# A change to a kernel

A Trainium2 kernel in raw Bass. Each change is traced through the code before it is run; then its result is given, and at the end why.

## The inputs

From the reference program:

~~~python
kernel_name = 'mk_decoder_preln_d1_seqx_r8_9f9217'
~~~

The reference program's inputs, by name, type and shape:

~~~text
x: float32 [128, 64, 128]
ctx_1024: float32 [128, 64, 128]
mask_Bx1xSxS2_bf0: bool [128, 1, 64, 64]
L0_attn_qkv_w: float32 [384, 128]
L0_attn_qkv_b: float32 [384]
L0_attn_out_w: float32 [128, 128]
L0_attn_out_b: float32 [128]
L0_xattn_wq_w: float32 [128, 128]
L0_xattn_wq_b: float32 [128]
L0_xattn_wk_w: float32 [128, 128]
L0_xattn_wk_b: float32 [128]
L0_xattn_wv_w: float32 [128, 128]
L0_xattn_wv_b: float32 [128]
L0_xattn_wo_w: float32 [128, 128]
L0_xattn_wo_b: float32 [128]
L0_xattn_ln_g: float32 [128]
L0_xattn_ln_b: float32 [128]
L0_ffn_centroids: float32 [8, 128]
L0_ffn_ln_g: float32 [8, 128]
L0_ffn_ln_b: float32 [8, 128]
L0_ffn_w1: float32 [8, 512, 128]
L0_ffn_b1: float32 [8, 512]
L0_ffn_w2: float32 [8, 128, 512]
L0_ffn_b2: float32 [8, 128]
~~~

## The kernel

This version passes the check below. Parts that the changes do not touch are left out, as marked.

~~~python
from contextlib import ExitStack
import numpy as np
import concourse.bass as bass
from concourse import mybir
FP32 = mybir.dt.float32
F32R = mybir.dt.float32r
BF16 = mybir.dt.bfloat16
I32 = mybir.dt.int32
U32 = mybir.dt.uint32
ALU = mybir.AluOpType
ACT = mybir.ActivationFunctionType
AX = mybir.AxisListType
P = 128
D = 128
H, HD = 16, 8
SQ = 64
J = 2
TG = J * P
E, F = 8, 512
FC = F // P
# ... lines 21 to 24 left out
C_M, C_V, C_RS, C_A, C_R, C_C, C_AL, C_ID = range(D, D + 8)
# ... lines 26 to 28 left out
    def at(self, n, name):
        if isinstance(n, int):
            n = min(n, self.total - 1)
        return n * len(self.names) + (self.names.index(name) + 1)
    def done(self, name):
        assert self.names[self.next] == name, (self.names[self.next], name)
        self.next = (self.next + 1) % len(self.names)
        return self.sem, 1
# ... lines 37 to 42 left out
    def done(self, name):
        return self.piece[name].done(name)
# ... lines 45 to 49 left out
        self.par = c % 2
# ... lines 51 to 54 left out
class Block:
# ... lines 56 to 63 left out
    def on(self, k):
        return Block(self.c + k, self.it, self.step)
# ... lines 66 to 70 left out
        if alone or eng.engine in (mybir.EngineType.Pool, mybir.EngineType.SP):
# ... lines 72 to 74 left out
def wait(eng, steps, n, name, alone=False):
    if isinstance(steps, Stage):
        steps = steps.piece[name]
    wait_for(eng, steps.sem, steps.at(n, name), alone)
def wait_dma(eng, sems, g, count=1):
    wait_for(eng, sems[g.par], (g.half + 1) * (16 * count))
def decoder_kernel(nc, x, ctx, mask, wself, wcross, bcol, brow, cent, w1t, lngb, b1c, w2t, b2r,
# ... lines 82 to 84 left out
    NT = T // P
# ... lines 86 to 92 stand in the diff
    c_rows = ctx.rearrange("b s d -> (b s) d")
# ... lines 94 to 97 left out
    with es:
# ... lines 99 to 106 left out
        wcx = sb("wcx", [P, 4 * D + E])
        wc = wcx[:, 0:4 * D].rearrange("p (i d) -> p i d", i=4)
        WOX = wcx[:, 3 * D:4 * D + E]
        bc = sb("bc", [P, 6])
        br = sb("br", [P, 6, D])
        BO, BO2, LNG, LNB = (br[:, i, :] for i in range(4))
        gc = sb("gc", [P, 2 * E])
# ... lines 114 to 116 left out
        orow = sb("orow", [P, 2 * D + 3 * E])
        kr = orow[:, 2 * D:2 * D + 3 * E]
        woT = sb("woT", [P, P])
# ... lines 120 to 125 left out
        identf = cf[:, o:o + P]
# ... lines 127 to 149 left out
        ones_b = sb("ones_b", [P, P], BF16)
        bkv = sb("bkv", [P, 2 * D], BF16)
        bo = sb("bo", [P, 2 * D + 3 * E], BF16)
# ... lines 153 to 157 left out
        mean_m = sb("mean_m", [P, P])
        bvx = sb("bvx", [P, P])
        w1 = sb("w1", [P, E, F])
        w2 = sb("w2", [P, E, FC, D])
        gb = sb("gb", [P, 2, E])
        b1 = sb("b1", [P, E, FC])
        b2 = sb("b2", [P, E, D])
# ... lines 165 to 168 left out
        xT = two("xT", [P, TG])
# ... lines 170 to 176 left out
        mt = two("mt", [P, J, 2, 4, 4], BF16)
# ... lines 178 to 180 left out
        on = two("on", [P, J, 2, 8, HD])
# ... lines 182 to 185 left out
        x1 = two("x1", [P, J, D])
        xn1 = two("xn1", [P, J, D + 3 * E])
        xT1 = two("xT1", [P, TG])
        q2 = two("q2", [P, TG])
        kv2 = two("kv2", [P, J, 2, D])
        mt2 = two("mt2", [P, 2, J, SQ])
        av = two("av", [P, TG])
        y1 = two("y1", [P, J, D + 3 * E])
# ... lines 194 to 215 left out
        cnt = sb("cnt", [P, E])
# ... lines 217 to 240 left out
        pri = sb("pri", [P, E], I32)
# ... lines 242 to 244 left out
        xh = two("xh", [P, D])
        bs = [sb(f"bs{i}", [P, D]) for i in range(RB)]
        xhT = two("xhT", [P, P])
        w1b = two("w1b", [P, F])
        hT = two("hT", [P, FC, P])
        yb = two("yb", [P, D])
        yo = [sb(f"yo{i}", [P, D]) for i in range(4)]
        quad = es.enter_context(nc.psum_tensor("quad", [P, 4, 512], FP32))
# ... lines 253 to 262 stand in the diff
        pe_s = stage_steps("pe_scores_for_max", "s0 s1 s2 s3 | m")
        pe_a = stage_steps("pe_attention", "s0 s1 s2 s3 | p0 | p1")
        pe_t = stage_steps("pe_cross", "cT | out | KV | xT | gram | Q2 | A | o2")
# ... lines 266 to 268 left out
        ac_a = stage_steps("act_exp", "e0 | e1")
        ac_t = stage_steps("act_cross", "cT | kv | n | xT | Q2 | A | s0 s1")
# ... lines 271 to 275 left out
        dv_t = stage_steps("dve_cross", "x1 | b0 b1 a0 a1 | mt | y1")
        dv_r = stage_steps("dve_route", "w0 w1 | b0 b1 a0 a1 | ab | af | g | i0 i1 | f | o | al | rk | tot | pr | sl | si")
# ... lines 278 to 299 left out
        s_part = sem("setup_output_bias")
        s_kv = sem("setup_key_value_bias")
# ... lines 302 to 305 left out
        s_pads = sem("pad_rows_known")
# ... lines 307 to 314 left out
        ffn = {k: Steps(sem(f"ffn_{k}"), k, NBLK) for k in
# ... lines 316 to 318 left out
        def wait_b(eng, kind, n):
            wait(eng, ffn[kind], n, kind)
# ... lines 321 to 323 left out
            wait_for(eng, d_o[b.c % 4], b.quarter * 16)
# ... lines 325 to 331 stand in the diff
        def rounds(one, count, early=None):
# ... lines 333 to 336 left out
        BANK = {
# ... lines 338 to 356 left out
            "values_keys0": bank[5],
            "values_keys1": bank[6],
# ... lines 359 to 374 stand in the diff
        @block.sync
        def _(sp):
            i1 = 4 * SQ + D + P
            def late_loads(i):
                if i == 0:
                    for dst, src in ((cf[:, i1:cf.shape[1]], consts[:, i1:cf.shape[1]]), (nqf[:, :], negq),
                                     (nkf[:, :], negk)):
                        sp.dma_start(dst, src).then_inc(d_const, 16)
# ... lines 383 to 454 left out
        def _(pe):
# ... lines 456 to 461 left out
            BEFORE = {
# ... lines 463 to 488 left out
                "values": [(dv_t, "y1", -4), (dv_s, "x", -2), (ac_t, "Q2", -4), (ac_t, "xT", -4),
# ... lines 490 to 505 stand in the diff
            }
            setup = {"bank": None}
            def free(g, use):
                if (use, g.n - NG) in DRAIN:
                    stage, name, n = DRAIN[use, g.n - NG]
                    wait(pe, stage, NG + n, name)
                    return
                if setup["bank"] is not None and BANK[use] is setup["bank"]:
                    pe.wait_ge(s_part, 1)
# ... lines 515 to 517 left out
            def constants():
                pe.wait_ge(d_bias, 16 * N_BIAS)
                pe.wait_ge(s_masks, 1)
                to = SETUP
# ... lines 522 to 598 left out
            def weighted(g, h_):
# ... lines 600 to 603 left out
                to = BANK["weighted"].rearrange("p (j a r q) -> p j a r q", j=J, a=2, r=4)
# ... lines 605 to 611 left out
            def ctx_turned(g):
# ... lines 613 to 618 left out
                for j in range(J):
                    last = tr(BANK["ctx_turned"][:, j * P:(j + 1) * P], cin[g.par][:, j, :], identf)
# ... lines 621 to 630 stand in the diff
                    mm(at("projected", g)[:, 0:J * D], ones_b[:, :], bo[:, 0:D].unsqueeze(1).broadcast_to((P, J, D)),
                       start=True, stop=False)
                wait(pe, dv_a, g.n, "tr")
# ... lines 634 to 638 left out
            def x1_turned(g):
                wait(pe, ac_t, g.n, "n")
# ... lines 641 to 656 stand in the diff
                    mm(BANK["cross_keys_values"], ones_b[:, :], bkv[:, :].unsqueeze(1).broadcast_to((P, J, 2 * D)),
# ... lines 658 to 663 left out
            def cross_queries(g):
# ... lines 665 to 671 stand in the diff
                free(g, "values_keys0")
# ... lines 673 to 682 left out
            def attended(g):
# ... lines 684 to 693 left out
                last.then_inc(*pe_t.done("A"))
# ... lines 695 to 712 stand in the diff
                wait(pe, dv_r, g.n, "o")
                free(g, "ranks")
# ... lines 715 to 739 left out
            def expert(b):
                if b.c == NB1:
                    pe.wait_ge(s_tab, 2)
                return nc.tensor.value_load(bti[0:1, 0, bass.ds(b.n, 1)], min_val=0, max_val=E - 1)
            def transposed(b):
                if b.c == 0:
                    wait(pe, ac_a, NG - 1, "e0")
                wait_b(pe, "dve_xh", b.n)
                tr(XT[b.c % 2][:, 0:P], xh[b.c % 2][:, :], identf).then_inc(*ffn["pe_xT"].done("pe_xT"))
            def hidden(b):
                u = b.c % 2
                if b.c == 0:
                    wait(pe, ac_a, NG - 1, "e1")
                if b.c == 1:
                    wait(pe, ac_t, NG - 3, "A")
                    wait(pe, dv_a, NG - 1, "ot")
                    wait(pe, dv_t, NG - 1, "mt")
                if b.c < 2:
                    wait_b(pe, "act_w1", b.n)
                wait_b(pe, "act_xT", b.n)
                for c in range(FC):
                    last = mm(HT[u][c // 2][:, (c % 2) * P:(c % 2 + 1) * P], w1b[u][:, c * P:(c + 1) * P],
                              xhT[u][:, :], start=True, stop=True)
                last.then_inc(*ffn["pe_h"].done("pe_h"))
# ... lines 764 to 778 stand in the diff
            g28, g29, g30, g31 = (Group(NG - k) for k in (4, 3, 2, 1))
# ... lines 780 to 788 stand in the diff
            transposed(Block(2))
            for c in range(1, NBLK + 1):
# ... lines 791 to 793 left out
                if c < NBLK:
                    e1 = expert(Block(c))
# ... lines 796 to 819 stand in the diff
            act, cp = nc.scalar.activation, nc.scalar.copy
# ... lines 821 to 862 left out
            def max_high(g):
# ... lines 864 to 867 left out
                act(mt[g.par][:, :, 0, :, :], mx[g.par][:, :, :].rearrange("p r (j i) -> p j r i", i=4), ACT.Copy,
                    scale=-1.0).then_inc(*ac_f.done("hi"))
# ... lines 870 to 887 left out
            def norm_x1(g):
                wait(ac, pe_t, g.n - 2, "xT")
                wait(ac, dv_t, g.n - 2, "y1")
                wait(ac, po_t, g.n, "mr")
                for j in range(J):
                    last = act(xn1[g.par][:, j, 0:D], x1[g.par][:, j, :], ACT.Identity, scale=rs["T"][g.par][:, j:j + 1],
                               bias=mr[g.par][:, j:j + 1])
                last.then_inc(*ac_t.done("n"))
            def x1_turned(g):
# ... lines 897 to 908 stand in the diff
                wait(ac, pe_t, g.n, "A")
                cp(av[g.par][:, :], at("attended", g)[:, 0:TG]).then_inc(*ac_t.done("A"))
            def squares(g):
                wait(ac, po_t, g.n - 2, "eps2")
                wait(ac, dv_t, g.n, "y1")
# ... lines 914 to 916 left out
            def token_ids(g):
# ... lines 918 to 920 left out
                cp(pay[g.par][:, :, C_ID].bitcast(I32), tok_i[:, g.n * J:(g.n + 1) * J]).then_inc(*ac_r.done("id"))
            def exp_affinity(g):
                wait(ac, dv_r, g.n - 2, "al")
                wait(ac, po_r, g.n, "z")
                act(ea[g.par][:, :], zn[g.par][:, :], ACT.Exp, scale=-1.0).then_inc(*ac_r.done("ea"))
                wait(ac, ac_r, g.n, "ea")
                act(ea1[g.par][:, :], ea[g.par][:, :], ACT.Copy, bias=1.0).then_inc(*ac_r.done("al1"))
                wait(ac, po_r, g.n, "mr")
                act(pay[g.par][:, :, C_C], pay[g.par][:, :, C_C], ACT.Copy, scale=-1.0).then_inc(*ac_r.done("neg"))
            def turned(b, e):
                wait_b(ac, "pe_xT", b.n)
                act(xhT[b.c % 2][:, :], XT[b.c % 2][:, 0:P], ACT.Identity, scale=gb[:, 0, bass.ds(e, 1)],
                    bias=gb[:, 1, bass.ds(e, 1)]).then_inc(*ffn["act_xT"].done("act_xT"))
            def relu(b, e):
                u = b.c % 2
                wait_b(ac, "pe_h", b.n)
                for c in range(2):
                    last = act(hT[u][:, c, :], HT[u][0][:, c * P:(c + 1) * P], ACT.Relu,
                               bias=b1[:, bass.ds(e, 1), c])
                last.then_inc(*ffn["act_relu"].done("act_relu"))
# ... lines 941 to 948 left out
            def base(b):
# ... lines 950 to 952 left out
                act(bs[q][:, :], rb[q][:, 0:D], ACT.Identity, scale=rb[q][:, C_R:C_R + 1],
                    bias=rb[q][:, C_C:C_C + 1]).then_inc(*ffn["act_base"].done("act_base"))
            def first_two(b):
                ac.wait_ge(d_late, 16 * N_LATE)
                ac.wait_ge(d_weights, 16 * N_WEIGHTS)
                ac.wait_ge(s_tab, 1)
# ... lines 959 to 966 stand in the diff
                stage(g, 5, attended)
# ... lines 968 to 989 left out
            g28, g29, g30, g31 = (Group(NG - k) for k in (4, 3, 2, 1))
            def step(b, e0, last):
# ... lines 992 to 994 left out
                if e2 is not None:
                    stage_w1(b.on(2), e2)
                    turned(b.on(2), e2)
                return e2
# ... lines 999 to 1034 stand in the diff
            v = nc.vector
            def stats(stage, g, src, dst, key, b, a):
                for j in range(J):
                    v.bn_stats(stat[key][g.par][:, j, :], src(j)).then_inc(*stage.done(f"{b}{j}"))
# ... lines 1039 to 1041 left out
            def identities():
# ... lines 1043 to 1054 left out
                for h_ in range(2):
                    at = slice(64 * h_, 64 * h_ + 64)
                    last = v.tensor_copy(ii[at, :, :], identf[at, at].unsqueeze(1).broadcast_to((64, 2, SQ)))
                last.then_inc(s_zero, 1)
            def picks():
                v.memset(pick[64:128, :, :, :], 0.0).then_inc(s_zero, 1)
                dv.wait_ge(s_zero, 5)
                for b in range(2):
                    at = slice(64 + 32 * b, 96 + 32 * b)
# ... lines 1064 to 1068 left out
                for c in range(2):
                    at = slice(64 * c, 64 * c + 64)
                    v.tensor_copy(headmask64[at, :], headmask[at, 64 * c:64 * c + 64])
                dv.wait_ge(s_pool, 2)
                for k in range(2):
                    v.memset(ohb[k][:, J, :], 0.0)
                    v.memset(xn1[k][:, :, D:D + 3 * E], 0.0)
# ... lines 1076 to 1092 stand in the diff
                dv.wait_ge(done, at + 6)
# ... lines 1094 to 1101 stand in the diff
                v.tensor_reduce(row_mean[:, 1:2], BO2, AX.X, ALU.add).then_inc(s_mean, 1)
# ... lines 1103 to 1106 left out
                v.tensor_scalar(row_mean[:, :], row_mean[:, :], -1.0 / D, None, ALU.mult).then_inc(s_mean, 1)
                v.memset(kd[:, E:2 * E], 0.0)
                v.tensor_tensor(cT, cT, from_[:, 2 * D:2 * D + E], ALU.subtract).then_inc(s_gain, 1)
# ... lines 1110 to 1112 left out
                v.tensor_scalar(orow[:, D:2 * D], BO2, row_mean[:, 1:2], None, ALU.add).then_inc(s_part, 1)
                v.tensor_scalar(ln_c[:, 0:1], ln_c[:, 0:1], row_mean[:, 1:2], None, ALU.add)
                dv.wait_ge(s_gain, 1)
                v.tensor_scalar(kd[:, 2 * E:3 * E], cT, ln_c[:, 2:3], None, ALU.mult)
# ... lines 1117 to 1126 stand in the diff
                stats(dv_l, g, lambda j: xin[g.par][:, j, :], lambda j: mv["L"][g.par][:, j, :], "L", "b", "a")
# ... lines 1128 to 1185 left out
            def x1_sum(g):
                wait_dma(dv, d_xr, g)
                wait(dv, dv_r, g.n - 2, "w1")
                wait(dv, dv_t, g.n - 2, "a1")
                wait(dv, pe_t, g.n, "out")
                v.tensor_tensor(x1[g.par][:, :, :].rearrange("p j d -> p (j d)"), at("projected", g)[:, 0:TG],
                                xr[g.par][:, :, :].rearrange("p j d -> p (j d)"), ALU.add
                                ).then_inc(*dv_t.done("x1"))
            def stats_x1(g):
                wait(dv, dv_t, g.n, "x1")
                wait(dv, po_t, g.n - 2, "mr")
                stats(dv_t, g, lambda j: x1[g.par][:, j, :], lambda j: mv["T"][g.par][:, j, :], "T", "b", "a")
            def own_head(g):
                wait(dv, pe_t, g.n - 2, "A")
                wait(dv, pe_t, g.n, "gram")
                v.tensor_tensor(mt2[g.par][:, :, :, :],
                                side[:, 1:1 + 2, 0:J * SQ].rearrange("p b (j d) -> p b j d", d=SQ),
                                headmask64[:, :].unsqueeze(1).unsqueeze(1).broadcast_to((P, 2, J, SQ)), ALU.mult
                                ).then_inc(*dv_t.done("mt"))
            def y_sum(g):
# ... lines 1206 to 1208 left out
                wait(dv, dv_r, g.n - 2, "ab")
# ... lines 1210 to 1216 stand in the diff
                wait(dv, po_t, g.n, "x1b")
                wait(dv, po_t, g.n, "zg")
                wait(dv, po_t, g.n, "pow2")
                wait_dma(dv, d_s, g.back(2), J)
                for j in range(J):
                    v.scalar_tensor_tensor(pay[g.par][:, j, 0:D], yg[g.par][:, j, :], sc[g.par][:, j, 0:1],
                                           x1[g.par][:, j, :], ALU.mult, ALU.add).then_inc(*dv_r.done(f"w{j}"))
            def stats_x2(g):
                wait(dv, dv_r, g.n, "w1")
                stats(dv_r, g, lambda j: pay[g.par][:, j, 0:D], lambda j: pay[g.par][:, j, C_M:C_V + 1],
                      "R", "b", "a")
            def scaled_scores(g):
                wait(dv, dv_t, g.n, "y1")
                wait(dv, po_t, g.n, "pow2")
                wait(dv, dv_r, g.n - 2, "af")
                v.tensor_tensor(tm[g.par][:, :, :, :],
                                y1[g.par][:, :, D:D + 3 * E].rearrange("p j (a e) -> p j a e", e=E),
                                sc[g.par][:, :, :].unsqueeze(3).broadcast_to((P, J, 3, E)), ALU.mult
                                ).then_inc(*dv_r.done("ab"))
            def affinities(g):
                wait(dv, dv_r, g.n, "ab")
                wait(dv, dv_r, g.n - 2, "i1")
                v.tensor_reduce(af[g.par][:, :, :], tm[g.par][:, :, :, :].rearrange("p j a e -> p j e a"), AX.X,
                                ALU.add).then_inc(*dv_r.done("af"))
# ... lines 1241 to 1280 left out
            def alpha(g):
                wait(dv, ac_r, g.n, "al1")
                v.reciprocal(pay[g.par][:, :, C_AL], ea1[g.par][:, :]).then_inc(*dv_r.done("al"))
            def place(g):
                wait(dv, dv_r, g.n - 1, "tot")
                wait(dv, dv_r, g.n - 2, "sl")
                wait(dv, pe_r, g.n, "rank")
                v.tensor_tensor(rk[g.par][:, :, :], at("ranks", g)[:, 0:J * E].rearrange("p (j e) -> p j e", e=E),
                                cnt[:, :].unsqueeze(1).broadcast_to((P, J, E)), ALU.add
                                ).then_inc(*dv_r.done("rk"))
            def counted(g):
                wait(dv, dv_r, g.n, "rk")
                v.tensor_tensor(cnt[:, :], cnt[:, :], at("ranks", g)[:, J * E:(J + 1) * E], ALU.add
                                ).then_inc(*dv_r.done("tot"))
                if g.n == GT - 1:
                    wait(dv, dv_r, g.n, "tot")
                    dv.wait_ge(s_early, 1)
                    v.scalar_tensor_tensor(te[:, :], cnt[:, :], -float(P - 1), over[:, :], ALU.add, ALU.add
                                           ).then_inc(s_early, 1)
            def own_rank(g):
                wait(dv, dv_r, g.n, "rk")
                wait(dv, dv_r, g.n, "o")
                v.tensor_tensor(rk[g.par][:, :, :], rk[g.par][:, :, :], ohb[g.par][:, 0:J, :], ALU.mult
                                ).then_inc(*dv_r.done("pr"))
            def slots(g):
                wait(dv, dv_r, g.n, "pr")
                wait(dv, dv_r, g.n - 2, "si")
                v.tensor_reduce(slf[g.par][:, :], rk[g.par][:, :, :], AX.X, ALU.add).then_inc(*dv_r.done("sl"))
            def slot_numbers(g):
                wait(dv, dv_r, g.n, "sl")
                wait_dma(dv, d_s, g.back(2), J)
                v.tensor_scalar(sli[g.par][:, :], slf[g.par][:, :], 0.0, None, ALU.add).then_inc(*dv_r.done("si"))
            def one(g):
# ... lines 1314 to 1321 left out
                stage(g, 8, counted)
                stage(g, 8, slot_numbers)
# ... lines 1324 to 1329 stand in the diff
                stage(g, 5, x1_sum)
                stage(g, 5, stats_x1)
# ... lines 1332 to 1340 left out
            def early_table(k):
                one_ = (P, NB1, E)
                g1, n1 = geb[:, 0:NB1, :], gnb[:, 0:NB1, :]
                if k == 0:
                    v.tensor_tensor(upto[:, :, :], iota8.unsqueeze(2).broadcast_to((P, E, E)),
# ... lines 1346 to 1354 stand in the diff
                    v.tensor_tensor(below[:, :, :], upto[:, :, :], full[:, :].unsqueeze(1).broadcast_to((P, E, E)),
                                    ALU.mult).then_inc(s_early, 1)
                    v.tensor_scalar(step_e[:, :], full[:, :], -float(P), float(CAP), ALU.mult, ALU.add)
                if k == 2:
# ... lines 1359 to 1361 left out
                    v.tensor_tensor(g1, blkno[:, 0:NB1].unsqueeze(2).broadcast_to(one_),
                                    cum1[:, :].unsqueeze(1).broadcast_to(one_), ALU.is_ge).then_inc(s_early, 1)
# ... lines 1364 to 1370 left out
                if k == 4:
# ... lines 1372 to 1376 left out
                    v.tensor_tensor(used[:, 1:E], least[:, 1:E], least[:, 0:E - 1], ALU.subtract).then_inc(s_early, 1)
                if k == 5:
                    dv.wait_ge(s_early, 12)
                    v.tensor_tensor(skip_e[:, :], used[:, 1:E + 1], used[:, 0:E], ALU.subtract).then_inc(s_early, 1)
                    v.tensor_scalar(used_0[:, :], used[:, 0:1], float(P), None, ALU.mult).then_inc(s_early, 1)
                    dv.wait_ge(s_early, 13)
                    v.tensor_scalar(skip_e[:, :], skip_e[:, :], float(P), float(CAP), ALU.mult, ALU.add)
# ... lines 1384 to 1395 stand in the diff
                if i == LOAD_AT + 4:
# ... lines 1397 to 1408 left out
            def last_table(k):
# ... lines 1410 to 1440 left out
                if k == 8:
                    dv.wait_ge(s_chain, 8)
                    v.tensor_tensor(bst[:, NB1:NBLK], bst[:, NB1:NBLK], row_2[:, :], ALU.add).then_inc(s_chain, 1)
                    v.tensor_scalar(bti[:, 0, NB1:NBLK], bex[:, NB1:NBLK], float(E - 1), None, ALU.min)
                if k == 9:
                    dv.wait_ge(s_chain, 9)
                    v.tensor_scalar(bti[:, 1, NB1:NBLK], bst[:, NB1:NBLK], float(E * CAP), None, ALU.min
                                    ).then_inc(s_tab, 1)
# ... lines 1449 to 1478 stand in the diff
            e1, e0 = expert(Block(0)), expert(Block(1))
# ... lines 1480 to 1527 stand in the diff
                    e0 = expert(Block(c + 1))
        @block.gpsimd
        def _(po):
# ... lines 1531 to 1577 left out
            def offset_x1(g):
                first(po, g, d_bias, 16 * N_BIAS)
                wait(po, dv_t, g.n, "a1")
                wait(po, ac_t, g.n, "n")
                v.tensor_tensor(x1[g.par][:, :, :], x1[g.par][:, :, :],
                                LNB.unsqueeze(1).broadcast_to((P, J, D)), ALU.add).then_inc(*po_t.done("x1b"))
# ... lines 1584 to 1593 left out
            def gain(g):
                wait(po, dv_r, g.n - 2, "w1")
                wait(po, dv_t, g.n, "y1")
                v.tensor_tensor(yg[g.par][:, :, :], y1[g.par][:, :, 0:D], LNG.unsqueeze(1).broadcast_to((P, J, D)),
                                ALU.mult).then_inc(*po_t.done("zg"))
# ... lines 1599 to 1608 left out
            def row_scalars(g):
                px = pay[g.par]
                if g.n == 0:
                    po.wait_ge(s_mask, 3)
                wait(po, po_r, g.n, "pow")
                v.tensor_tensor(px[:, :, C_R], pen[:, g.n * J:(g.n + 1) * J], px[:, :, C_RS], ALU.add
                                ).then_inc(*po_r.done("R"))
                v.tensor_tensor(px[:, :, C_C], px[:, :, C_M], px[:, :, C_RS], ALU.mult).then_inc(*po_r.done("mr"))
            def scaled_affinity(g):
                wait(po, ac_r, g.n - 2, "ea")
                wait(po, po_r, g.n, "pow")
                wait(po, dv_r, g.n, "g")
                v.tensor_tensor(zn[g.par][:, :], best[g.par][:, :], pay[g.par][:, :, C_RS], ALU.mult
                                ).then_inc(*po_r.done("z"))
# ... lines 1623 to 1657 left out
                ).then_inc(d_o[b.c % 4], 16)
# ... lines 1659 to 1697 stand in the diff
    t = nb * SQ
# ... lines 1699 to 1704 left out
    scale = 1.0 / np.sqrt(np.float64(HD))
# ... lines 1706 to 1717 left out
    earlier = np.arange(SQ)[None, :] < q[:, None]
# ... lines 1719 to 1758 left out
~~~

## The check

Each version is built for the chip and then run in the instruction-level simulator with its race detector on. The run must end, and the outputs must be finite and agree with the reference within bounds. A version can fail by a data race, a semaphore race, a deadlock, NaN or inf, wrong values, a read of memory that it has not written, or a refusal by the build. The simulator fills memory that was never written with NaN and refuses most reads of bytes that still belong to an earlier tile. The race detector takes semaphore waits and drains, with what follows from them, as order. Queue order serves between TensorE's matmuls and transposes, except in the row-tile case below; on another engine it does not order a compute instruction's write after an earlier compute instruction's read, whatever the distance. It also counts as data races, when nothing orders them, two engines on one PSUM bank and 32-partition quadrant, reads included; two matmuls from different row tiles of one tiling mode into one bank and quadrant; and two Pool instructions in which different Q7 cores both read or both write the same 16 partitions, the cores being counted from each operand's start partition. A wait on an engine's compute instruction covers its earlier compute instructions. Most reads of SBUF or PSUM bytes last written under another tensor's name are refused, padding included.

## Change 1, to the kernel above

~~~diff
--- before.py
+++ after.py
@@ -86,7 +86,7 @@
     NG = NT // J
     CAP = T + P
     NBLK = NT + E - 1
-    NB1, GT = 32, 20
+    NB1, GT = 38, 23
     NB2 = NBLK - NB1
     assert RB <= NB1 and NB1 * P <= GT * TG - E * (P - 1)
     x_rows = x.rearrange("b s d -> (b s) d")
@@ -253,10 +253,8 @@
         side = es.enter_context(nc.psum_tensor("side", [P, 4, 512], FP32))
         bank = [quad[:, i, :] for i in range(4)] + [side[:, i, :] for i in range(4)]
         M = bank[0:2]
-        XT = bank[0:2]
+        XT, YB = bank[0:2], bank[4:6]
         HT = [bank[2:4], bank[6:8]]
-        def YB(b):
-            return bank[5] if b.c < SHARED else bank[4 + b.c % 2]
         def stage_steps(name, pieces):
             return Stage(name, pieces, NG, sem)
         pe_f = stage_steps("pe_front", "xT | QK | V")
@@ -325,7 +323,6 @@
         block = es.enter_context(nc.Block())
         DEPTH = 8
         FIRST, TOTAL = DEPTH + 2, NG + DEPTH
-        SHARED = 20
         def stage(g, back, op, *args):
             if g.back(back).within(NG):
                 op(g.back(back), *args)
@@ -359,16 +356,16 @@
             "weighted": bank[7],
             "values": bank[4],
         }
-        MOVED = {"ranks": NG - 4, "projected": NG - 1, "attended": NG - 2}
+        MOVED = {"ranks": NG - 3, "projected": NG - 1, "attended": NG - 2, "x1_turned": NG - 2,
+                 "cross_queries": NG - 2, "cross_output": NG - 2}
         def at(use, g):
-            return bank[4] if use in MOVED and g.n >= MOVED[use] else BANK[use]
+            return bank[1][:, P:512] if use in MOVED and g.n >= MOVED[use] else BANK[use]
         N_CONST, N_BIAS, N_LATE, N_WEIGHTS = 3, 10, 4, 2 * E
         LOAD_AT, WEIGHTS_AT = 4, 10
-        KV_READY, OUT_READY, WHOLE = 8, 9, 3
+        KV_READY, OUT_READY, KV_WHOLE, OUT_WHOLE = 8, 9, 3, 4
         CT = 2
         SETUP = bank[5]
-        EARLY_AT = NG - 4
-        PARTS = 6
+        EARLY_AT = (NG - 4, NG - 1, NG, NG + 1, NG + 2, NG + 3)
         def first(eng, g, sem_, count):
             if g.n == 0:
                 eng.wait_ge(sem_, count)
@@ -490,16 +487,15 @@
                     (ac_f, "V1", -1)],
             }
             DRAIN = {
-                ("x1_turned", -2): (dv_t, "y1", -3),
-                ("ranks", -4): (ac_t, "xT", -2),
-                ("cross_queries", -2): (dv_r, "tot", -4),
-                ("projected", -1): (ac_t, "Q2", -2),
-                ("attended", -2): (dv_t, "x1", -1),
+                ("x1_turned", -2): (ac_a, "e0", -1),
+                ("cross_queries", -2): (ac_t, "xT", -2),
+                ("attended", -2): (ac_t, "Q2", -2),
                 ("cross_output", -2): (ac_t, "A", -2),
-                ("x1_turned", -1): (dv_t, "y1", -2),
+                ("projected", -1): (dv_t, "y1", -2),
+                ("ranks", -3): (dv_t, "x1", -1),
+                ("x1_turned", -1): (dv_r, "tot", -3),
                 ("cross_queries", -1): (ac_t, "xT", -1),
-                ("ranks", -3): (ac_t, "Q2", -1),
-                ("attended", -1): (dv_r, "tot", -3),
+                ("attended", -1): (ac_t, "Q2", -1),
                 ("cross_output", -1): (ac_t, "A", -1),
                 ("ranks", -2): (dv_t, "y1", -1),
                 ("ranks", -1): (dv_r, "tot", -2),
@@ -621,10 +617,10 @@
                 last.then_inc(*pe_t.done("cT"))
             def projected(g):
                 first(pe, g, s_part, 1)
-                if g.n == WHOLE:
+                if g.n == OUT_WHOLE:
                     pe.wait_ge(s_part, OUT_READY)
                 free(g, "projected")
-                if g.n < WHOLE:
+                if g.n < OUT_WHOLE:
                     mm(at("projected", g)[:, 0:J * D], mean_m[:, :], orow[:, 0:D].unsqueeze(1).broadcast_to((P, J, D)),
                        start=True, stop=False)
                 else:
@@ -641,16 +637,16 @@
                 free(g, "x1_turned")
                 if g.n == 0:
                     wait(pe, ac_t, CT, "cT")
-                    mm(BANK["x1_turned"][:, TG:TG + E], woT[:, :], gc[:, 0:E], start=True, stop=True)
-                for j in range(J):
-                    last = tr(BANK["x1_turned"][:, j * P:(j + 1) * P], xn1[g.par][:, j, 0:D], identf)
+                    mm(at("x1_turned", g)[:, TG:TG + E], woT[:, :], gc[:, 0:E], start=True, stop=True)
+                for j in range(J):
+                    last = tr(at("x1_turned", g)[:, j * P:(j + 1) * P], xn1[g.par][:, j, 0:D], identf)
                 last.then_inc(*pe_t.done("xT"))
             def cross_keys_values(g):
                 first(pe, g, d_bias, 16 * N_BIAS)
-                if g.n == WHOLE:
+                if g.n == KV_WHOLE:
                     pe.wait_ge(s_kv, KV_READY)
                 free(g, "cross_keys_values")
-                if g.n < WHOLE:
+                if g.n < KV_WHOLE:
                     mm(BANK["cross_keys_values"], mean_m[:, :], br[:, 4:6, :].rearrange("p a d -> p (a d)").unsqueeze(1).broadcast_to((P, J, 2 * D)),
                        start=True, stop=False)
                 else:
@@ -665,7 +661,7 @@
                 first(pe, g, s_part, 1)
                 wait(pe, ac_t, g.n, "xT")
                 free(g, "cross_queries")
-                mm(BANK["cross_queries"][:, 0:TG], wc[:, 0, :], xT1[g.par][:, :], start=True, stop=True
+                mm(at("cross_queries", g)[:, 0:TG], wc[:, 0, :], xT1[g.par][:, :], start=True, stop=True
                    ).then_inc(*pe_t.done("Q2"))
             def values_keys(g):
                 wait(pe, ac_t, g.n, "kv")
@@ -695,18 +691,18 @@
             def cross_output(g):
                 free(g, "cross_output")
                 W = D + 3 * E
-                if g.n < WHOLE:
-                    mm(BANK["cross_output"][:, 0:J * W], mean_m[:, :], orow[:, D:D + W].unsqueeze(1).broadcast_to((P, J, W)),
+                if g.n < OUT_WHOLE:
+                    mm(at("cross_output", g)[:, 0:J * W], mean_m[:, :], orow[:, D:D + W].unsqueeze(1).broadcast_to((P, J, W)),
                        start=True, stop=False)
                 else:
-                    mm(BANK["cross_output"][:, 0:J * W], ones_b[:, :], bo[:, D:D + W].unsqueeze(1).broadcast_to((P, J, W)),
+                    mm(at("cross_output", g)[:, 0:J * W], ones_b[:, :], bo[:, D:D + W].unsqueeze(1).broadcast_to((P, J, W)),
                        start=True, stop=False)
                 for j in range(J):
-                    mm(BANK["cross_output"][:, j * W + D:j * W + D + 2 * E], xT1[g.par][:, j * P:(j + 1) * P],
+                    mm(at("cross_output", g)[:, j * W + D:j * W + D + 2 * E], xT1[g.par][:, j * P:(j + 1) * P],
                        gc[:, :], start=False, stop=False)
                 wait(pe, ac_t, g.n, "A")
                 for j in range(J):
-                    last = mm(BANK["cross_output"][:, j * W:j * W + D + E], av[g.par][:, j * P:(j + 1) * P], WOX,
+                    last = mm(at("cross_output", g)[:, j * W:j * W + D + E], av[g.par][:, j * P:(j + 1) * P], WOX,
                               start=False, stop=j == J - 1)
                 last.then_inc(*pe_t.done("o2"))
             def ranks(g):
@@ -764,15 +760,13 @@
             def second(b, e):
                 u = b.c % 2
                 if b.c == 0:
-                    wait(pe, dv_t, NG - 1, "mt")
-                if b.c == SHARED:
-                    wait(pe, dv_r, NG - 1, "tot")
-                if 0 < b.c <= SHARED:
-                    wait_b(pe, "dve_yb", b.n - 1)
+                    wait(pe, dv_t, NG - 3, "y1")
+                if b.c == 1:
+                    wait(pe, dv_r, NG - 4, "tot")
                 wait_b(pe, "act_relu", b.n)
                 wait_b(pe, "dve_relu", b.n)
                 for c in range(FC):
-                    last = mm(YB(b)[:, 0:D], hT[u][:, c, :], w2[:, bass.ds(e, 1), c, :],
+                    last = mm(YB[u][:, 0:D], hT[u][:, c, :], w2[:, bass.ds(e, 1), c, :],
                               start=c == 0, stop=c == FC - 1)
                 last.then_inc(*ffn["pe_y"].done("pe_y"))
             rounds(one, NG + 4)
@@ -780,9 +774,9 @@
             pe.wait_ge(s_tab, 1)
             e1 = expert(Block(0))
             transposed(Block(0))
-            transposed(Block(1))
             x1_turned(g30)
             ranks(g28)
+            transposed(Block(1))
             hidden(Block(0))
             cross_queries(g30)
             hidden(Block(1))
@@ -796,24 +790,24 @@
                 if c + 2 < NBLK:
                     transposed(Block(c + 2))
                 if c == 1:
-                    projected(g31)
-                if c == 2:
                     attended(g30)
                 if c == 3:
                     cross_output(g30)
                 if c == 5:
-                    x1_turned(g31)
-                if c == 6:
-                    cross_queries(g31)
+                    projected(g31)
                 if c == 7:
                     ranks(g29)
-                if c == 9:
+                if c == 10:
+                    x1_turned(g31)
+                if c == 12:
+                    cross_queries(g31)
+                if c == 14:
                     attended(g31)
-                if c == 10:
+                if c == 16:
                     cross_output(g31)
-                if c == 12:
+                if c == 18:
                     ranks(g30)
-                if c == 16:
+                if c == 24:
                     ranks(g31)
         @block.scalar
         def _(ac):
@@ -897,12 +891,12 @@
                 wait(ac, pe_t, g.n - 2, "o2")
                 wait(ac, pe_t, g.n, "xT")
                 if g.n == 0:
-                    cp(wcx[:, 4 * D:4 * D + E], BANK["x1_turned"][:, TG:TG + E])
-                cp(xT1[g.par][:, :], BANK["x1_turned"][:, 0:TG]).then_inc(*ac_t.done("xT"))
+                    cp(wcx[:, 4 * D:4 * D + E], at("x1_turned", g)[:, TG:TG + E])
+                cp(xT1[g.par][:, :], at("x1_turned", g)[:, 0:TG]).then_inc(*ac_t.done("xT"))
             def cross_queries(g):
                 wait(ac, pe_t, g.n - 2, "A")
                 wait(ac, pe_t, g.n, "Q2")
-                act(q2[g.par][:, :], BANK["cross_queries"][:, 0:TG], ACT.Identity, bias=bc[:, 4:5]
+                act(q2[g.par][:, :], at("cross_queries", g)[:, 0:TG], ACT.Identity, bias=bc[:, 4:5]
                     ).then_inc(*ac_t.done("Q2"))
             def attended(g):
                 wait(ac, pe_t, g.n - 2, "o2")
@@ -959,8 +953,6 @@
                 e0, e1 = expert(b), expert(b.on(1))
                 stage_w1(b, e0)
                 stage_w1(b.on(1), e1)
-                turned(b, e0)
-                turned(b.on(1), e1)
                 return e0, e1
             def one(g):
                 stage(g, 0, norm_x)
@@ -999,36 +991,38 @@
             attended(g29)
             exp(g31, 0)
             exp(g31, 1)
+            e0, e1 = first_two(Block(0))
             norm_x1(g30)
+            turned(Block(0), e0)
+            x1_turned(g30)
+            turned(Block(1), e1)
             squares(g29)
             token_ids(g29)
-            e0, e1 = first_two(Block(0))
-            x1_turned(g30)
+            cross_queries(g30)
             exp_affinity(g28)
-            cross_queries(g30)
             for c in range(NBLK):
                 e0, e1 = e1, step(Block(c), e0, NBLK)
                 if c == 2:
                     attended(g30)
-                if c == 3:
-                    norm_x1(g31)
-                if c == 4:
+                if c == 5:
                     squares(g30)
                     token_ids(g30)
-                if c == 5:
+                if c == 7:
                     exp_affinity(g29)
+                if c == 9:
+                    norm_x1(g31)
+                if c == 11:
                     x1_turned(g31)
-                if c == 6:
+                if c == 13:
                     cross_queries(g31)
-                if c == 9:
+                if c == 14:
+                    exp_affinity(g30)
+                if c == 15:
                     attended(g31)
-                if c == 10:
-                    exp_affinity(g30)
-                if c == 11:
+                if c == 18:
                     squares(g31)
-                if c == 13:
                     token_ids(g31)
-                if c == 16:
+                if c == 24:
                     exp_affinity(g31)
         @block.vector
         def _(dv):
@@ -1076,17 +1070,19 @@
                     for b in range(2):
                         last = v.memset(vau[k][64 * b:64 * b + 64, :, :, 16 * b + HD:16 * b + HD + 1], 1.0)
                 last.then_inc(s_vec, 1)
-            def in_parts(src, to, k, done):
+            def in_parts(src, to, k, done, second):
                 own = slice(k * 2 * D, k * 2 * D + src.shape[1])
                 p0, p1, p2 = (part[i][:, own] for i in range(3))
                 r1, r2 = (rest[i][:, own] for i in range(2))
                 at = 1 if done is s_part else 0
-                v.tensor_copy(p0, src).then_inc(done, 1)
-                dv.wait_ge(done, at + 1)
-                v.tensor_tensor(r1, src, p0, ALU.subtract).then_inc(done, 1)
-                dv.wait_ge(done, at + 2)
-                v.tensor_copy(p1, r1).then_inc(done, 1)
-                v.tensor_scalar(to, p0, identf[:, 0:1], None, ALU.mult).then_inc(done, 1)
+                if not second:
+                    v.tensor_copy(p0, src).then_inc(done, 1)
+                    dv.wait_ge(done, at + 1)
+                    v.tensor_tensor(r1, src, p0, ALU.subtract).then_inc(done, 1)
+                    dv.wait_ge(done, at + 2)
+                    v.tensor_copy(p1, r1).then_inc(done, 1)
+                    v.tensor_scalar(to, p0, identf[:, 0:1], None, ALU.mult).then_inc(done, 1)
+                    return
                 dv.wait_ge(done, at + 4)
                 v.tensor_tensor(r2, r1, p1, ALU.subtract).then_inc(done, 1)
                 v.scalar_tensor_tensor(to, p1, identf[:, 1:2], to, ALU.mult, ALU.add).then_inc(done, 1)
@@ -1094,8 +1090,8 @@
                 v.tensor_copy(p2, r2).then_inc(done, 1)
                 dv.wait_ge(done, at + 7)
                 v.scalar_tensor_tensor(to, p2, identf[:, 2:3], to, ALU.mult, ALU.add).then_inc(done, 1)
-            def key_value_bias():
-                in_parts(br[:, 4:6, :].rearrange("p a d -> p (a d)"), bkv[:, :], 0, s_kv)
+            def key_value_bias(second):
+                in_parts(br[:, 4:6, :].rearrange("p a d -> p (a d)"), bkv[:, :], 0, s_kv, second)
             def centred():
                 dv.wait_ge(d_bias, 16 * N_BIAS)
                 v.tensor_reduce(row_mean[:, 0:1], wc[:, 3, :], AX.X, ALU.add)
@@ -1117,10 +1113,15 @@
                 v.tensor_scalar(gc[:, 0:E], cT, ln_c[:, 1:2], None, ALU.mult).then_inc(s_gain, 1)
                 dv.wait_ge(s_gain, 2)
                 v.tensor_scalar(kd[:, 0:E], gc[:, 0:E], ln_c[:, 0:1], None, ALU.mult).then_inc(s_gain, 1)
-            def output_bias():
+            def output_bias(second):
                 dv.wait_ge(s_part, 1)
                 dv.wait_ge(s_turn, 1)
-                in_parts(orow[:, :], bo[:, :], 1, s_part)
+                in_parts(orow[:, :], bo[:, :], 1, s_part, second)
+            def bias_parts(i):
+                if i in (5, 6):
+                    key_value_bias(i == 6)
+                if i in (7, 8):
+                    output_bias(i == 8)
             def stats_x(g):
                 wait(dv, po_l, g.n - 2, "eps")
                 wait_dma(dv, d_x, g)
@@ -1210,7 +1211,7 @@
                 wait(dv, ac_t, g.n, "n")
                 wait(dv, pe_t, g.n, "o2")
                 v.tensor_tensor(y1[g.par][:, :, :].rearrange("p j d -> p (j d)"),
-                                BANK["cross_output"][:, 0:J * (D + 3 * E)],
+                                at("cross_output", g)[:, 0:J * (D + 3 * E)],
                                 xn1[g.par][:, :, :].rearrange("p j d -> p (j d)"), ALU.add
                                 ).then_inc(*dv_t.done("y1"))
             def x2_sum(g):
@@ -1324,6 +1325,9 @@
                 stage(g, 8, alpha)
                 stage(g, 7, x2_sum)
                 stage(g, 7, scaled_scores)
+                bias_parts(g.c)
+                if g.c in EARLY_AT:
+                    early_table(EARLY_AT.index(g.c))
                 stage(g, 4, max_by_head)
                 stage(g, 7, affinities)
                 stage(g, 7, stats_x2)
@@ -1346,9 +1350,9 @@
                                     iota8.unsqueeze(1).broadcast_to((P, E, E)), ALU.is_ge)
                     v.tensor_scalar(row_k[:, :], blkno, float(P), None, ALU.mult)
                     v.memset(used[:, :], 0.0)
+                if k == 1:
                     dv.wait_ge(s_early, 2)
                     v.tensor_scalar(te[:, :], te[:, :], 7, None, ALU.logical_shift_right).then_inc(s_early, 1)
-                if k == 1:
                     dv.wait_ge(s_early, 3)
                     v.tensor_copy(full[:, :], te[:, :]).then_inc(s_early, 1)
                     dv.wait_ge(s_early, 4)
@@ -1384,12 +1388,6 @@
                     dv.wait_ge(s_early, 14)
                     v.tensor_scalar(row_2[:, :], row_k[:, 0:NB2], used_0[:, 0:1], None, ALU.add).then_inc(s_early, 1)
             def setup(i):
-                if i == 5:
-                    key_value_bias()
-                if i == 6:
-                    output_bias()
-                if EARLY_AT <= i < EARLY_AT + PARTS:
-                    early_table(i - EARLY_AT)
                 if i == LOAD_AT + 5:
                     v.tensor_scalar(over[:, :], iota8, -float(CAP), float(P - 1), ALU.mult, ALU.add
                                     ).then_inc(s_early, 1)
@@ -1449,30 +1447,86 @@
             def finish(b, e):
                 u, q = b.c % 2, b.c % RB
                 wait_b(dv, "pe_y", b.n)
-                v.tensor_tensor(yb[u][:, :], YB(b)[:, 0:D], b2[:, bass.ds(e, 1), :], ALU.add
+                v.tensor_tensor(yb[u][:, :], YB[u][:, 0:D], b2[:, bass.ds(e, 1), :], ALU.add
                                 ).then_inc(*ffn["dve_yb"].done("dve_yb"))
                 wait_b(dv, "dve_yb", b.n)
                 wait_b(dv, "act_base", b.n)
                 wait_out(dv, b)
                 v.scalar_tensor_tensor(yo[b.c % 4][:, :], yb[u][:, :], rb[q][:, C_AL:C_AL + 1], bs[q][:, :],
                                        ALU.mult, ALU.add).then_inc(*ffn["dve_yo"].done("dve_yo"))
-            def second_residual(g):
-                x2_sum(g)
-                scaled_scores(g)
-                affinities(g)
-                stats_x2(g)
             def chosen(g):
                 largest(g)
                 largest_at(g)
                 first_of_them(g)
                 choose(g)
-            def placed(g):
-                place(g)
-                counted(g)
-                own_rank(g)
-                slots(g)
-                slot_numbers(g)
             g28, g29, g30, g31 = (Group(NG - k) for k in (4, 3, 2, 1))
+            def leftovers(c):
+                if c == 1:
+                    own_rank(g28)
+                    slots(g28)
+                    slot_numbers(g28)
+                    alpha(g28)
+                if c == 2:
+                    x2_sum(g29)
+                    scaled_scores(g29)
+                    affinities(g29)
+                if c == 3:
+                    stats_x2(g29)
+                if c == 4:
+                    y_sum(g30)
+                if c == 5:
+                    chosen(g29)
+                if c == 6:
+                    x1_sum(g31)
+                if c == 7:
+                    stats_x1(g31)
+                if c == 8:
+                    place(g29)
+                    counted(g29)
+                    own_rank(g29)
+                if c == 9:
+                    slots(g29)
+                    slot_numbers(g29)
+                    alpha(g29)
+                if c == 10:
+                    x2_sum(g30)
+                    scaled_scores(g30)
+                    affinities(g30)
+                if c == 11:
+                    stats_x2(g30)
+                if c == 12:
+                    chosen(g30)
+                if c == 17:
+                    y_sum(g31)
+                if c == 19:
+                    place(g30)
+                    counted(g30)
+                    own_rank(g30)
+                if c == 20:
+                    slots(g30)
+                    slot_numbers(g30)
+                    alpha(g30)
+                if c == 21:
+                    x2_sum(g31)
+                    scaled_scores(g31)
+                    affinities(g31)
+                if c == 22:
+                    stats_x2(g31)
+                if c == 23:
+                    chosen(g31)
+                if c == 25:
+                    place(g31)
+                    counted(g31)
+                    own_rank(g31)
+                    wait(dv, dv_r, g31.n, "tot")
+                    v.tensor_copy(pri[:, :], cnt[:, :]).then_inc(s_pads, 1)
+                if c == 26:
+                    slots(g31)
+                    slot_numbers(g31)
+                    alpha(g31)
+                if 26 <= c < 31:
+                    last_table(2 * (c - 26))
+                    last_table(2 * (c - 26) + 1)
             dv.wait_ge(d_late, 16 * N_LATE)
             rows_in(Block(0))
             rows_in(Block(1))
@@ -1480,48 +1534,17 @@
             weighted_turned(g31)
             inverse(g31)
             rows_in(Block(2))
-            placed(g28)
+            place(g28)
+            counted(g28)
             turned_back(g31)
             rows_in(Block(3))
-            alpha(g28)
             relu(Block(0), e1)
             for c in range(1, NBLK + 1):
-                if c == 2:
-                    second_residual(g29)
-                    x1_sum(g31)
-                    stats_x1(g31)
-                if c == 4:
-                    y_sum(g30)
-                    chosen(g29)
-                if c == 7:
-                    second_residual(g30)
-                if c == 8:
-                    placed(g29)
-                    alpha(g29)
-                if c == 9:
-                    chosen(g30)
-                if c == 11:
-                    y_sum(g31)
-                if c == 13:
-                    placed(g30)
-                    alpha(g30)
-                if c == 14:
-                    second_residual(g31)
-                if c == 15:
-                    chosen(g31)
-                if c == 17:
-                    placed(g31)
-                    wait(dv, dv_r, g31.n, "tot")
-                    v.tensor_copy(pri[:, :], cnt[:, :]).then_inc(s_pads, 1)
-                    alpha(g31)
-                if 18 <= c < 23:
-                    last_table(2 * (c - 18))
                 if c + 3 < NBLK:
                     rows_in(Block(c + 3))
                 if c < NBLK:
                     relu(Block(c), e0)
-                if 18 <= c < 23:
-                    last_table(2 * (c - 18) + 1)
+                leftovers(c)
                 finish(Block(c - 1), e1)
                 e1 = e0
                 if c + 1 < NBLK:
@@ -1659,39 +1682,42 @@
             g28, g29, g30, g31 = (Group(NG - k) for k in (4, 3, 2, 1))
             divide(g31)
             std_y(g29)
-            scatter_rows(g28)
+            offset_x1(g30)
             for c in range(NBLK):
                 if c == 1:
+                    scatter_rows(g28)
+                if c == 3:
+                    std_x2(g29)
+                if c == 4:
+                    row_scalars(g29)
+                if c == 5:
+                    gain(g30)
+                    scaled_affinity(g29)
+                if c == 6:
+                    std_y(g30)
+                if c == 7:
                     std_x1(g31)
-                    offset_x1(g30)
-                if c == 2:
-                    std_x2(g29)
-                if c == 3:
-                    scaled_affinity(g29)
-                    row_scalars(g29)
-                if c == 4:
-                    gain(g30)
-                    std_y(g30)
+                if c == 9:
+                    scatter_rows(g29)
+                if c == 11:
+                    std_x2(g30)
                     offset_x1(g31)
-                if c == 7:
-                    std_x2(g30)
-                if c == 8:
-                    scatter_rows(g29)
-                if c == 9:
+                if c == 12:
+                    row_scalars(g30)
+                if c == 13:
                     scaled_affinity(g30)
-                    row_scalars(g30)
-                if c == 11:
+                if c == 17:
                     gain(g31)
-                if c == 12:
+                if c == 19:
                     std_y(g31)
-                if c == 13:
+                if c == 20:
                     scatter_rows(g30)
-                if c == 14:
+                if c == 22:
                     std_x2(g31)
-                if c == 15:
+                if c == 23:
+                    row_scalars(g31)
                     scaled_affinity(g31)
-                    row_scalars(g31)
-                if c == 17:
+                if c == 26:
                     scatter_rows(g31)
                 scatter(Block(c))
 def _constants(nb):
~~~

### Trace

1. Hunks in order.
- `NB1, GT` become 38, 23.
- `XT, YB = bank[0:2], bank[4:6]`; `SHARED` goes.
- `MOVED` gains `x1_turned`, `cross_queries` and `cross_output` from NG-2, and `ranks` starts at NG-3. `at` returns `bank[1][:, P:512]` instead of bank 4.
- `WHOLE` splits into `KV_WHOLE` 3 and `OUT_WHOLE` 4. `EARLY_AT` becomes a tuple.
- `DRAIN` is rewritten.
- PE: `x1_turned`, `cross_queries` and `cross_output` go through `at`; the `second` waits change; `transposed(Block(1))` moves after `ranks(g28)`; the tail schedule changes.
- ACT: reads go through `at`; both `turned` calls leave `first_two` and stand around `x1_turned(g30)`; the tail schedule changes.
- DVE: `in_parts` is cut in two phases; `bias_parts` and `early_table` move into `one`; `leftovers(c)` replaces the inline tail.
- Pool: tail schedule.

2. Constants. The names g28 to g31 suggest NG = 32, so NT = 64 and NBLK = 71. The assert needs 38*128 = 4864 <= 23*256 - 8*127 = 4872, which holds. NB2 = 33. The sizes of `geb` and `gnb` are left out.

3. Early table. `counted` with g.n == 22 runs at back 8, round 30, and raises `s_early` to 2 (`over` gave 1). `early_table(1)` runs at round 31 and waits for 2, then 3, then 4. Part 0 at round 28 no longer waits and touches only `upto`, `row_k` and `used`. Part 5 falls in round NG+3 = 35. PE runs `rounds(one, NG + 4)`, rounds 0 to 35; the DVE call is left out.

4. Bias parts. For `s_part`, at = 1. The first phase ends at 5 (p0 2, r1 3, p1 4, `to` 5). The second waits for 5, then adds r2 6, stt 7, p2 8, stt 9. `OUT_READY` is 9, reached in DVE round 8. `x1_sum` is at back 5, so `projected(4)` is consumed in DVE round 9, after that. For `s_kv` the same sum gives 8 in round 6, before group 3 needs it. Counts agree.

5. Widths in the moved region. It has 512 - 128 = 384 columns. `cross_output` takes 2*152 = 304, TG is 256, ranks take 24. Only group 0 uses TG:TG+E, and it stays in `BANK`. All fit in one bank.

6. The moved region lies in bank 1, and `XT[1]` is bank 1, columns 0:P. Disjoint columns do not help: the Trainium skill's PSUM page says that engines on one bank and 32-partition quadrant at once collide whether or not they touch the same bytes. So every PE write in bank 1 has to be ordered against every ACT or DVE read of it. Is that so in the late tail?
- PE c=10: `x1_turned(g31)` needs ACT `n` of g31, issued after `step(9)`, whose last act is `turned(11)`. The earlier odd read is covered.
- PE c=11: `transposed(13)`. ACT reads it in `step(11)` and only then, at c == 11, reads `x1_turned(g31)`. That read waits for nothing later on PE, but PE's next bank 1 write is `cross_queries(g31)` at c=12, which waits `ac_t` "xT" of g31. A wait on a later ACT instruction covers `turned(13)` too. Closed.
- Here the ACT order is first the odd `turned`, then the moved read.

7. Same question at the start of the tail. PE queue: `transposed(Block(0))` bank 0, `x1_turned(g30)` bank 1, `ranks(g28)` (NG-4 is below NG-3, so native bank), `transposed(Block(1))` bank 1, `hidden(Block(0))`, `cross_queries(g30)` bank 1, `hidden(Block(1))`. ACT queue: `turned(Block(0), e0)`, `x1_turned(g30)`, `turned(Block(1), e1)`, ..., `cross_queries(g30)`. The ACT order is the reverse of step 6.

8. First pair: ACT `cp(xT1..., at("x1_turned", g)[:, 0:TG])` reads bank 1; PE `tr(XT[1][:, 0:P], xh[1]...)` writes bank 1. What does `transposed(Block(1))` wait for? Only `wait_b(pe, "dve_xh", b.n)`; its `ac_a` wait is under `b.c == 0` and concerns an earlier ACT instruction. `ranks(g28)` waits `dv_r` "o" and then `free`; the -4 entry, which was `(ac_t, "xT", -2)`, is gone from `DRAIN`, and the generic `BEFORE["ranks"]` is left out. This pair therefore rests partly on an unseen line.

9. Second pair, on printed lines: ACT `turned(Block(1))` reads `XT[1][:, 0:P]`; PE `cross_queries(g30)` writes `bank[1][:, P:P+256]`. The PE waits before that write are:
- `wait(pe, ac_t, g.n, "xT")`, and `DRAIN` ("cross_queries", -2) = `(ac_t, "xT", -2)`, the same instruction, after which `free` returns. ACT issues it before `turned(Block(1))`, so it does not cover that read.
- `hidden(Block(0))`: `ac_a` "e1", `act_w1` of block 0, `act_xT` of block 0. All are earlier on ACT than `turned(Block(1))`.
- The wait on `act_xT` of block 1 is in `hidden(Block(1))`, queued behind `cross_queries(g30)`.
In the other direction, `turned(Block(1))` waits `pe_xT` of block 1, which precedes the `cross_queries` matmul. So nothing orders the ACT read and the PE write, in one bank and on all four quadrants.

10. Further trips. PE c=1 issues `transposed(Block(3))` and then `attended(g30)`, both bank 1, with `DRAIN` `(ac_t, "Q2", -2)`. ACT reads block 3's transpose in `step(Block(1))`, after its `cross_queries(g30)`. That drain does not cover the read either; some waits of `attended` are left out. Odd c = 3 has the same form: `transposed(Block(5))`, then `cross_output(g30)` waiting for "A" of g30, which ACT issues after `step(2)` and before `turned` of block 5 in `step(3)`.

11. Could a deadlock come first? PE `projected(g31)` at c=5 needs y1 of g30 (DVE c=4), which needs o2 (PE c=3). `ranks(g29)` at c=7 needs x1 of g31 (DVE c=6). `x1_turned(g31)` at c=10 needs tot of g29 (DVE c=8) and n of g31 (ACT c=9, from Pool c=7). `ranks(g30)` at 18 needs DVE 17, `ranks(g31)` at 24 needs DVE 19 and 23. Each need points to an earlier place, so no cycle appears. Pool `scatter_rows(g28)` at c=1 follows DVE `leftovers(1)`.

12. Weighing. Counts, widths and the late tail hold. The unordered pair of step 9 exists on every schedule and rests on printed waits alone; steps 8 and 10 add likely ones. The values may well come out right, since the columns are disjoint. The race detector is expected to report a PSUM bank conflict on bank 1 between TensorE and ScalarE.

Verdict before the run: it fails with a data race (chance of passing: 6 in 100).

### Result

The version failed with a data race.

~~~text
PsumBankConflict: PSUM bank conflict (core 0): Activation READ(quad) and the earlier PE WRITE(quad) both use PSUM bank 1, partitions 0-31, and nothing orders them: the earlier instruction is PE instruction #3711 and engine Activation is only synchronized with PE instructions through #3707.
Prior Instruction I-7557 :  PE Matmult wait:S[ffn_dve_xh]>=2 out=[dt.float32@quad_set+512:[[2048, 128], [1, 128]]] in=[dt.float32@cf_set+384:[[791, 128], [1, 128]], dt.float32@xh_1_set:[[128, 128], [1, 128]]] start_tensor_calc=True stop_tensor_calc=True is_transpose=True tile_size=(128, 128) tile_position=(0, 0)  update:S[ffn_pe_xT]++1
Current Instruction I-12865 : ACT TensorCopy wait:S[pe_cross_xT]>=31 out=[dt.float32@xT1_0_set:[[256, 128], [1, 256]]] in=[dt.float32@quad_set+640:[[2048, 128], [1, 256]]]  update:S[act_cross_xT]++1
~~~

## Trying a fix

Step 8 found this pair: the PE transpose waiting for `ffn_dve_xh` 2 writes block 1 at `quad` +512; the ACT copy waiting for `pe_cross_xT` 31 reads g30 at +640. Both use bank 1. Steps 9 and 10 share the root, so `XT` has to leave bank 1.

~~~diff
--- before.py
+++ after.py
@@ -254,5 +254,5 @@
         bank = [quad[:, i, :] for i in range(4)] + [side[:, i, :] for i in range(4)]
         M = bank[0:2]
-        XT, YB = bank[0:2], bank[4:6]
+        XT, YB = [bank[0], bank[0]], bank[4:6]
         HT = [bank[2:4], bank[6:8]]
         def stage_steps(name, pieces):
@@ -741,4 +741,6 @@
                 if b.c == 0:
                     wait(pe, ac_a, NG - 1, "e0")
+                if b.c > 0:
+                    wait_b(pe, "act_xT", b.n - 1)
                 wait_b(pe, "dve_xh", b.n)
                 tr(XT[b.c % 2][:, 0:P], xh[b.c % 2][:, :], identf).then_inc(*ffn["pe_xT"].done("pe_xT"))
~~~

Bank 1 now holds only the moved uses, chained by `DRAIN`. In bank 0 each transpose waits for ACT's read of the block before. No cycle appears: ACT issues `turned(Block(0), e0)` before `x1_turned(g30)`, and later `turned` calls need only earlier PE work. `ac_a` "e0" likely frees both banks. The risk is a second fault hidden in the rescheduled tail, where many waits are left out; the printed ones hold. Chance of passing: 77 in 100.

The patched version passed the check.

The run confirms that the shared bank 0, with one added wait for each block but the first, clears the report; it was not run on a chip. It is a cure. The try's "has to leave bank 1" is too strong: waits that order each transpose and its read against the moved writes and reads would also remove the conflict. Given up is the second transpose buffer for all 71 blocks, even after the last moved use. The forecast's "Bank 1 now holds only the moved uses" is true of the tail alone: in earlier rounds the scores use both banks. What "e0" frees was a guess at left-out lines.

## Why change 1 failed

The deciding rule comes from the Trainium skill's PSUM page and the stated check: two engines conflict on one bank and quadrant even at disjoint columns. Before the change the moved stages went to bank 4, apart from the transposes in banks 0 and 1. A chip is at risk too: where the accesses overlap, the page gives `PSUM_COLLISION`, status 1004, and mostly wrong read data.

The trace in hindsight. The trace's verdict was right. Step 7 decided it by setting the two queues side by side. Step 8 named the reported pair but left it partly open on the omitted `BEFORE["ranks"]`; the message settles that nothing there orders it. Step 9's pair was not reported, and the patched version removes it together with those of step 10, since no block's transpose through `XT` is left in bank 1.

Step 12 is false where it says that "the late tail" holds. Step 6 followed ACT's reads up to `cross_queries(g31)` and no read by DVE. At c=17 PE issues `transposed(Block(19))` into bank 1 while DVE's `y_sum(g31)` may be reading `cross_output` there, and no printed wait orders them. That race is likely, not shown by a run; the same edit takes it away. The message also bears out step 2's NG = 32.

To carry over. When a change places two uses in one PSUM bank and a shared 32-partition quadrant, compare the issue order of their accesses on every engine that touches them, and find a wait, or a chain of waits, that orders each pair of accesses by different engines, reads against reads included; disjoint columns give no protection.
